# Layer norm, linear attention and top-2 mixture-of-experts feed-forward block

A Trainium2 kernel in raw Bass, and a series of changes to it. Each change is traced through the code, then its result is given.

The kernel normalises 2048 tokens on the Vector engine, transposes them on the Tensor engine into `XNT`, and from there computes router logits and the query, key and value projections. For each of four batches the Scalar and GpSimd engines form the feature maps `PK` and `PQ`, the Tensor engine sums key-value products, and the Vector engine masks them per head into `KVD` and divides numerators by denominators. Routing builds one-hot tables whose product gives each of 39 tiles its token rows, a comparison with `base` gives each tile its expert, and GpSimd then gathers rows, three tiles in flight, while the Tensor engine runs gate, up and down matmuls in 13 turns. Results are scattered to `expert_rows`, loaded back and added to the attention output. Each engine has its own program, the eight PSUM banks are shared by hand, and counting semaphores order every hand-over.

## The inputs

The reference program's inputs, by name, type and shape:

~~~text
L0_attn_x: float32 [4, 512, 128]
L0_attn_w_qkv: float32 [384, 128]
L0_attn_w_out: float32 [128, 128]
L0_attn_b_out: float32 [128]
L0_ffn_router_w: float32 [8, 128]
L0_ffn_gate_w: float32 [8, 512, 128]
L0_ffn_up_w: float32 [8, 512, 128]
L0_ffn_down_w: float32 [8, 128, 512]
~~~

## The kernel

This version passes the check below.

~~~python
from contextlib import ExitStack
import numpy as np
import concourse.bass as bass
from concourse import mybir
F32 = mybir.dt.float32
F16 = mybir.dt.float16
I32 = mybir.dt.int32
U32 = mybir.dt.uint32
ALU = mybir.AluOpType
ACT = mybir.ActivationFunctionType
AX_X = mybir.AxisListType.X
P = 128
D = 128
NBATCH, SEQ = 4, 512
T = NBATCH * SEQ
NT = T // P
TPB = SEQ // P
H, HD = 16, 8
E, I = 8, 512
IC = I // P
TOP = 2
NS = (TOP * T + E * (P - 1)) // P
RING = 3
NR = NS // RING
NWORD = RING + 2
assert NR * RING == NS
LN_EPS, Z_EPS = 1e-5, 1e-6
TAKEN = 1e30
NO_ROW = 2 * TOP * T
_SIZES = dict(ident=P, upper=P, ones=P, prefix=P, total=E, rev=E, tiles=NS, lanes=P, steps=NT,
              below=E * E, code=TOP * NT, heads=D)
COL, _at = {}, 0
for _name, _n in _SIZES.items():
    COL[_name] = (_at, _at + _n)
    _at += _n
NCONST = _at
WARM = 4
def constants():
    c = np.zeros((P, NCONST), np.float32)
    p = np.arange(P)
    def put(name, value):
        c[:, COL[name][0]:COL[name][1]] = value
    put("ident", np.eye(P))
    put("upper", p[:, None] < p[None, :])
    put("ones", 1.0)
    tile, expert = p // E, p % E
    put("prefix", (expert[:, None] == expert) & (tile[:, None] < tile))
    put("total", expert[:, None] == np.arange(E))
    put("rev", E - np.arange(E))
    put("tiles", np.arange(NS))
    put("lanes", p)
    put("steps", P * np.arange(NT))
    put("below", (np.arange(E)[None, :] < np.arange(E)[:, None]).reshape(-1))
    token = P * np.arange(NT)[None, :] + p[:, None] + 1
    put("code", np.concatenate([-token, token], 1))
    put("heads", (p[:, None] // HD) == (p[None, :] // HD))
    return c
def moe_attention_block(nc, x, wqkv, wout, bout, router, gate, up, down, const, out):
    with ExitStack() as ctx:
        def sb(name, shape, dt=F32):
            return ctx.enter_context(nc.sbuf_tensor(name, shape, dt))
        def sem(name):
            return ctx.enter_context(nc.semaphore(name))
        bank = [ctx.enter_context(nc.psum_tensor(f"bank{n}", [P, 512], F32)) for n in range(8)]
        xn_rows = nc.dram_tensor("xn_rows", (T, D), F32, kind="Internal").ap()
        expert_rows = nc.dram_tensor("expert_rows", (TOP * T, D), F32, kind="Internal").ap()
        X = sb("X", [P, NT, D])
        XN = sb("XN", [P, NT, D])
        XNT = sb("XNT", [P, T])
        Wqkv = sb("Wqkv", [P, 3 * D])
        Wout = sb("Wout", [P, D])
        Bout = sb("Bout", [P, D])
        Wr = sb("Wr", [P, E])
        Wg = sb("Wg", [P, E * I])
        Wu = sb("Wu", [P, E * I])
        Wd = sb("Wd", [P, E * I])
        K = sb("K", [P, NCONST])
        stats = sb("stats", [P, NT, 6])
        mv = sb("mv", [P, NT, 2])
        var = sb("var", [P, NT])
        std = sb("std", [P, NT])
        rstd = sb("rstd", [P, NT])
        newt = sb("newt", [P, NT])
        rs = sb("rs", [P, NT])
        ek = sb("ek", [P, 2, SEQ])
        rk = sb("rk", [P, 2, SEQ])
        eq = sb("eq", [P, 2, SEQ])
        rq = sb("rq", [P, 2, SEQ])
        PK = sb("PK", [P, NBATCH, SEQ])
        PQ = sb("PQ", [P, NBATCH, SEQ])
        V1 = sb("V1", [P, NT, D + 1])
        KVD = sb("KVD", [P, NBATCH, 2, D])
        eps = sb("eps", [P, 1])
        den = sb("den", [P, 2, SEQ])
        OT = sb("OT", [P, 2, SEQ])
        XB = sb("XB", [P, NT, D])
        top = sb("top", [P, TOP, NT])
        L2 = sb("L2", [P, NT, E])
        Ls = sb("Ls", [P, NT, E])
        Ex = sb("Ex", [P, NT, E])
        ssum = sb("ssum", [P, NT])
        rsum = sb("rsum", [P, NT])
        Pr = sb("Pr", [P, NT, E])
        cand = sb("cand", [P, NT, E])
        mark = sb("mark", [P, NT])
        OH = sb("OH", [P, TOP, NT, E])
        M16 = sb("M16", [P, NT * E], F16)
        psum2 = sb("psum2", [P, NT])
        WT = sb("WT", [P, TOP, NT, E])
        WTs = sb("WTs", [P, NT, E])
        upper16 = sb("upper16", [P, P], F16)
        ones16 = sb("ones16", [P, P], F16)
        prefix16 = sb("prefix16", [P, P], F16)
        total16 = sb("total16", [P, E], F16)
        tot16 = sb("tot16", [P, P], F16)
        cnt = sb("cnt", [P, E])
        gt = sb("gt", [P, E, NT])
        ntile = sb("ntile", [P, E])
        basep = sb("basep", [P, E, E])
        base = sb("base", [P, E])
        slot = sb("slot", [P, NT, E])
        pos = sb("pos", [P, TOP, NT])
        posi = sb("posi", [P, TOP * NT], I32)
        hilo = sb("hilo", [P, 2, TOP * NT], I32)
        hilo16 = sb("hilo16", [P, 2, TOP * NT], F16)
        tiles16 = sb("tiles16", [P, NS, TOP * NT], F16)
        lanes16 = sb("lanes16", [P, P, TOP * NT], F16)
        code16 = sb("code16", [P, TOP * NT], F16)
        OHcode = sb("OHcode", [P, NS, TOP * NT], F16)
        OHlo = sb("OHlo", [P, P, TOP * NT], F16)
        code = sb("code_of_slot", [P, NS])
        row1 = sb("row1", [P, NS])
        second = sb("second", [P, NS])
        pad = sb("pad", [P, NS])
        IDX = sb("IDX", [P, NS, 2], U32)
        ge = sb("ge", [P, NS, E])
        eid = sb("eid", [P, NS + 2])
        words = sb("words", [P, NR])
        word = sb("word", [P, NR], I32)
        sumw = sb("sumw", [P, E])
        meanw = sb("meanw", [P, E])
        scale = sb("scale", [P, NS])
        gidx = sb("gidx", [P, RING, 1], U32)
        sidx = sb("sidx", [P, RING, 1], U32)
        XG = sb("XG", [P, RING, D])
        XGT = sb("XGT", [P, RING, P])
        SG = sb("SG", [P, I])
        HG = sb("HG", [P, I])
        HT = sb("HT", [P, I])
        Y = sb("Y", [P, RING, D])
        Y01 = sb("Y01", [P, TOP, NT, D])
        def k_(name, n=None):
            a, b = COL[name]
            return K[:, a:b]
        def over_tiles(ap, n=NT):
            return ap.unsqueeze(1).to_broadcast([P, n, E])
        def over_experts(ap, n=NT):
            return ap.unsqueeze(2).to_broadcast([P, n, E])
        x_loaded = [sem(f"x_loaded{q}") for q in range(NBATCH)]
        const_loaded = sem("const_loaded")
        attn_weights_loaded = sem("attn_weights_loaded")
        gate_loaded = sem("gate_loaded")
        up_loaded = sem("up_loaded")
        down_loaded = sem("down_loaded")
        dve_step = sem("dve_step")
        var_ready = sem("var_ready")
        std_ready = sem("std_ready")
        xn_ready = sem("xn_ready")
        xn_stored = sem("xn_stored")
        xt_made = sem("xt_made")
        xt_copied = sem("xt_copied")
        consts16 = sem("consts16")
        logits_made = sem("logits_made")
        shifted = sem("shifted")
        exp_ready = sem("exp_ready")
        chosen = sem("chosen")
        tot_made = sem("tot_made")
        tot_copied = sem("tot_copied")
        rank_made = sem("rank_made")
        weights_ready = sem("weights_ready")
        sumw_made = sem("sumw_made")
        tables_ready = sem("tables_ready")
        onehot_ready = sem("onehot_ready")
        code_made = sem("code_made")
        index_ready = sem("index_ready")
        word_ready = sem("word_ready")
        mean_step = sem("mean_step")
        den_made = sem("den_made")
        den_taken = sem("den_taken")
        inverted = sem("inverted")
        eps_ready = sem("eps_ready")
        k_made = sem("k_made")
        v_made = sem("v_made")
        q_made = sem("q_made")
        k_taken = sem("k_taken")
        negative = sem("negative")
        k_terms = sem("k_terms")
        q_terms = sem("q_terms")
        v_taken = sem("v_taken")
        q_taken = sem("q_taken")
        phik_ready = sem("phik_ready")
        phiq_ready = sem("phiq_ready")
        v_ones = sem("v_ones")
        kv_made = sem("kv_made")
        kv_ready = sem("kv_ready")
        num_made = sem("num_made")
        o_ready = sem("o_ready")
        proj_made = sem("proj_made")
        proj_added = sem("proj_added")
        xb_ready = sem("xb_ready")
        gathered = [sem(f"gathered{r}") for r in range(RING)]
        scattered = [sem(f"scattered{r}") for r in range(RING)]
        indices_copied = sem("indices_copied")
        xgt_made = sem("xgt_made")
        xgt_copied = sem("xgt_copied")
        gate_made = sem("gate_made")
        up_made = sem("up_made")
        silu_ready = sem("silu_ready")
        hidden_ready = sem("hidden_ready")
        ht_made = sem("ht_made")
        ht_copied = sem("ht_copied")
        y_made = sem("y_made")
        y_ready = sem("y_ready")
        first_loaded = [sem(f"first_loaded{q}") for q in range(NBATCH)]
        second_loaded = [sem(f"second_loaded{q}") for q in range(NBATCH)]
        final_step = sem("final_step")
        final_ready = sem("final_ready")
        out_stored = sem("out_stored")
        x_d = x.rearrange("(q c p) d -> q p c d", p=P, c=TPB)
        xn_d = xn_rows.rearrange("(q c p) d -> q p c d", p=P, c=TPB)
        er_d = expert_rows.rearrange("(k q c p) d -> k q p c d", k=TOP, p=P, c=TPB)
        out_d = out.rearrange("(q c p) d -> q p c d", p=P, c=TPB)
        def quarter(buf, q):
            return buf[:, q * TPB:(q + 1) * TPB, :]
        def turn_bank(q):
            return bank[6 + q % 2]
        def kv_bank(b):
            return bank[5][:, b * (D + 1):(b + 1) * (D + 1)] if b < 3 else bank[2][:, 0:D + 1]
        def num_bank(b):
            return bank[(7, 4)[b % 2]]
        def den_bank(b):
            return bank[(6, 0)[b % 2]]
        def proj_bank(b):
            return bank[(1, 2)[b % 2]]
        block = ctx.enter_context(nc.Block())
        @block.sync
        def _(sp):
            for q in range(0, NBATCH, 2):
                sp.dma_start(quarter(X, q), x_d[q]).then_inc(x_loaded[q], 16)
            sp.dma_start(Wr[:], router).then_inc(attn_weights_loaded, 16)
            sp.dma_start(Wqkv[:], wqkv).then_inc(attn_weights_loaded, 16)
            sp.dma_start(Wout[:], wout).then_inc(attn_weights_loaded, 16)
            sp.dma_start(Bout[:], bout.partition_broadcast(P)).then_inc(attn_weights_loaded, 16)
            sp.dma_start(Wg[:], gate).then_inc(gate_loaded, 16)
            sp.dma_start(Wu[:], up).then_inc(up_loaded, 16)
            sp.dma_start(Wd[:], down).then_inc(down_loaded, 16)
            for r in range(RING):
                sp.wait_ge(scattered[r], 16 * NR)
            for q in range(NBATCH):
                sp.dma_start(quarter(Y01[:, 0], q), er_d[0, q]).then_inc(first_loaded[q], 16)
            for q in range(NBATCH):
                sp.wait_ge(final_ready, q + 1)
                sp.dma_start(out_d[q], quarter(X, q)).then_inc(out_stored, 16)
            sp.wait_ge(out_stored, 16 * NBATCH)
        @block.scalar
        def _(act):
            for q in range(1, NBATCH, 2):
                act.dma_start(quarter(X, q), x_d[q]).then_inc(x_loaded[q], 16)
            act.dma_start(K[:], const).then_inc(const_loaded, 16)
            act.wait_ge(var_ready, 1)
            nc.scalar.activation(std[:], var[:], ACT.Sqrt).then_inc(std_ready, 1)
            for q in range(NBATCH):
                act.wait_ge(xt_made, q + 1)
                nc.scalar.copy(XNT[:, q * SEQ:(q + 1) * SEQ], turn_bank(q)[:]).then_inc(xt_copied, 1)
                act.wait_ge(xn_ready, (q + 1) * TPB)
                act.dma_start(xn_d[q], quarter(XN, q)).then_inc(xn_stored, 16)
            taken = [0]
            def phi_terms(source, ez, rz, done, done_value, b):
                if b >= 2:
                    act.wait_ge(done_value, b - 1)
                nc.scalar.activation(ez[:, b % 2], source, ACT.Relu, scale=-1.0).then_inc(negative, 1)
                taken[0] += 1
                nc.scalar.activation(rz[:, b % 2], source, ACT.Relu).then_inc(done[0], 1)
                act.wait_ge(negative, taken[0])
                nc.scalar.activation(ez[:, b % 2], ez[:, b % 2], ACT.Exp, scale=-1.0).then_inc(done[1], 1)
            for b in range(NBATCH):
                act.wait_ge(k_made, b + 1)
                phi_terms(bank[0][:], ek, rk, (k_taken, k_terms), phik_ready, b)
                act.wait_ge(v_made, b + 1)
                nc.scalar.copy(V1[:, b * TPB:(b + 1) * TPB, 0:D],
                               bank[1][:].rearrange("p (c d) -> p c d", d=D)).then_inc(v_taken, 1)
                act.wait_ge(q_made, b + 1)
                phi_terms(bank[2][:], eq, rq, (q_taken, q_terms), phiq_ready, b)
                if b == 0:
                    act.wait_ge(shifted, 1)
                    nc.scalar.activation(Ex[:], Ls[:], ACT.Exp).then_inc(exp_ready, 1)
            nc.scalar.preload_act_table(ACT.Silu)
            act.wait_ge(eps_ready, 1)
            for b in range(NBATCH):
                act.wait_ge(den_made, b + 1)
                if b >= 2:
                    act.wait_ge(o_ready, b - 1)
                nc.scalar.activation(den[:, b % 2], den_bank(b)[:], ACT.Identity,
                                     bias=eps[:]).then_inc(den_taken, 1)
            def activate(s, first=False):
                act.wait_ge(gate_made, s + 1)
                if not first:
                    act.wait_ge(hidden_ready, s)
                nc.scalar.activation(SG[:], bank[0][:], ACT.Silu).then_inc(silu_ready, 1)
                act.wait_ge(ht_made, s + 1)
                if not first:
                    act.wait_ge(y_made, s)
                nc.scalar.copy(HT[:], bank[2][:]).then_inc(ht_copied, 1)
            activate(0, first=True)
            with act.Fori(1, NS) as s:
                activate(s)
            for q in range(NBATCH):
                if q == 0:
                    for r in range(RING):
                        act.wait_ge(scattered[r], 16 * NR)
                act.dma_start(quarter(Y01[:, 1], q), er_d[1, q]).then_inc(second_loaded[q], 16)
        @block.gpsimd
        def _(pool):
            nc.gpsimd.memset(V1[:, :, D:D + 1], 1.0).then_inc(v_ones, 1)
            nc.gpsimd.memset(eps[:], Z_EPS).then_inc(eps_ready, 1)
            pool.wait_ge(const_loaded, 16)
            nc.gpsimd.tensor_copy(upper16[:], k_("upper"))
            nc.gpsimd.tensor_copy(ones16[:], k_("ones"))
            nc.gpsimd.tensor_copy(prefix16[:], k_("prefix"))
            nc.gpsimd.tensor_copy(total16[:], k_("total")).then_inc(consts16, 1)
            pool.wait_ge(consts16, 1)
            for q in range(NBATCH):
                pool.wait_ge(x_loaded[q], 16)
            pool.wait_ge(attn_weights_loaded, 64)
            nc.gpsimd.tensor_tensor(XB[:], X[:], Bout[:].unsqueeze(1).to_broadcast([P, NT, D]),
                                    ALU.add).then_inc(xb_ready, 1)
            def phi(b):
                for terms, ez, rz, to, done in ((k_terms, ek, rk, PK, phik_ready),
                                                (q_terms, eq, rq, PQ, phiq_ready)):
                    pool.wait_ge(terms, b + 1)
                    nc.gpsimd.tensor_tensor(to[:, b], ez[:, b % 2], rz[:, b % 2], ALU.add).then_inc(done, 1)
            for b in range(NBATCH):
                phi(b)
            pool.wait_ge(index_ready, 1)
            pool.wait_ge(xn_stored, 16 * NBATCH)
            def gather(r, tile):
                nc.gpsimd.tensor_copy(gidx[:, r], IDX[:, tile, 0:1]).then_inc(indices_copied, 1)
                pool.wait_ge(indices_copied, 1)
                nc.gpsimd.indirect_dma_start(
                    XG[:, r], None, xn_rows, bass.IndirectOffsetOnAxis(gidx[:, r], 0)).then_inc(gathered[r], 16)
                pool.sem_clear(indices_copied)
            def scatter(r, tile):
                nc.gpsimd.tensor_copy(sidx[:, r], IDX[:, tile, 1:2]).then_inc(indices_copied, 1)
                pool.wait_ge(indices_copied, 1)
                nc.gpsimd.indirect_dma_start(
                    expert_rows, bass.IndirectOffsetOnAxis(sidx[:, r], 0), Y[:, r], None,
                    bounds_check=TOP * T - 1, oob_is_err=False).then_inc(scattered[r], 16)
                pool.sem_clear(indices_copied)
            for r in range(RING):
                gather(r, slice(r, r + 1))
            with pool.Fori(0, NR - 1) as i:
                for r in range(RING):
                    s = i * RING + r
                    pool.wait_ge(xgt_made, s + 1)
                    gather(r, bass.ds(s + RING, 1))
                    pool.wait_ge(y_ready, s + 1)
                    scatter(r, bass.ds(s, 1))
            for r in range(RING):
                s = NS - RING + r
                pool.wait_ge(y_ready, s + 1)
                scatter(r, slice(s, s + 1))
            for r in range(RING):
                pool.wait_ge(scattered[r], 16 * NR)
        @block.vector
        def _(dve):
            steps = [0]
            def step(ins):
                steps[0] += 1
                ins.then_inc(dve_step, 1)
                dve.wait_ge(dve_step, steps[0])
            v = nc.vector
            for q in range(NBATCH):
                dve.wait_ge(x_loaded[q], 16)
                for t in range(q * TPB, (q + 1) * TPB):
                    last = v.bn_stats(stats[:, t], X[:, t])
            step(last)
            for t in range(NT):
                last = v.bn_aggr(mv[:, t], stats[:, t])
            step(last)
            v.tensor_scalar(var[:], mv[:, :, 1], LN_EPS, None, ALU.add).then_inc(var_ready, 1)
            dve.wait_ge(std_ready, 1)
            step(v.reciprocal(rstd[:], std[:]))
            step(v.tensor_tensor(newt[:], rstd[:], rstd[:], ALU.mult))
            step(v.tensor_tensor(newt[:], newt[:], var[:], ALU.mult))
            step(v.tensor_scalar(newt[:], newt[:], -0.5, 1.5, ALU.mult, ALU.add))
            step(v.tensor_tensor(rs[:], rstd[:], newt[:], ALU.mult))
            for t in range(NT):
                v.tensor_scalar(XN[:, t], X[:, t], mv[:, t, 0:1], rs[:, t:t + 1],
                                ALU.subtract, ALU.mult).then_inc(xn_ready, 1)
            dve.wait_ge(const_loaded, 16)
            v.tensor_copy(tiles16[:], k_("tiles").unsqueeze(2).to_broadcast([P, NS, TOP * NT]))
            v.tensor_copy(code16[:], k_("code"))
            v.tensor_copy(lanes16[:], k_("lanes").unsqueeze(2).to_broadcast(
                [P, P, TOP * NT])).then_inc(tables_ready, 1)
            dve.wait_ge(logits_made, NBATCH)
            L = bank[3][:, 0:NT * E].rearrange("p (t e) -> p t e", e=E)
            step(v.tensor_reduce(top[:, 0], L, AX_X, ALU.max))
            def choose(k, logits):
                step(v.tensor_tensor(cand[:], logits, over_experts(top[:, k]), ALU.is_ge))
                step(v.tensor_tensor(cand[:], cand[:], over_tiles(k_("rev")), ALU.mult))
                step(v.tensor_reduce(mark[:], cand[:], AX_X, ALU.max))
                step(v.tensor_tensor(OH[:, k], over_tiles(k_("rev")), over_experts(mark[:]), ALU.is_equal))
            choose(0, L)
            step(v.scalar_tensor_tensor(L2[:], OH[:, 0], -TAKEN, L, ALU.mult, ALU.add))
            step(v.tensor_reduce(top[:, 1], L2[:], AX_X, ALU.max))
            choose(1, L2[:])
            v.tensor_tensor(M16[:].rearrange("p (t e) -> p t e", e=E), OH[:, 0], OH[:, 1],
                            ALU.add).then_inc(chosen, 1)
            v.tensor_tensor(Ls[:], L, over_experts(top[:, 0]), ALU.subtract).then_inc(shifted, 1)
            dve.wait_ge(tot_made, 1)
            v.tensor_copy(tot16[:], bank[7][:, 256:384]).then_inc(tot_copied, 1)
            dve.wait_ge(exp_ready, 1)
            step(v.tensor_reduce(ssum[:], Ex[:], AX_X, ALU.add))
            step(v.reciprocal(rsum[:], ssum[:]))
            step(v.tensor_tensor(Pr[:], Ex[:], over_experts(rsum[:]), ALU.mult))
            step(v.tensor_tensor(WT[:], OH[:], Pr[:].unsqueeze(1).to_broadcast([P, TOP, NT, E]), ALU.mult))
            step(v.tensor_tensor(WTs[:], WT[:, 0], WT[:, 1], ALU.add))
            step(v.tensor_reduce(psum2[:], WTs[:], AX_X, ALU.add))
            step(v.reciprocal(psum2[:], psum2[:]))
            v.tensor_tensor(WTs[:], WTs[:], over_experts(psum2[:]), ALU.mult).then_inc(weights_ready, 1)
            dve.wait_ge(rank_made, 1)
            v.tensor_copy(cnt[:], bank[4][:, P:P + E])
            step(v.tensor_tensor(gt[:], bank[4][:, P:P + E].unsqueeze(2).to_broadcast([P, E, NT]),
                                 k_("steps").unsqueeze(1).to_broadcast([P, E, NT]), ALU.is_gt))
            step(v.tensor_reduce(ntile[:], gt[:], AX_X, ALU.add))
            step(v.tensor_tensor(basep[:], ntile[:].unsqueeze(1).to_broadcast([P, E, E]),
                                 k_("below").rearrange("p (a b) -> p a b", b=E), ALU.mult))
            step(v.tensor_reduce(base[:], basep[:], AX_X, ALU.add))
            step(v.scalar_tensor_tensor(slot[:], over_tiles(base[:]), float(P),
                                        bank[4][:, 0:P].rearrange("p (t e) -> p t e", e=E),
                                        ALU.mult, ALU.add))
            step(v.tensor_tensor(WT[:], OH[:], slot[:].unsqueeze(1).to_broadcast([P, TOP, NT, E]), ALU.mult))
            step(v.tensor_reduce(pos[:], WT[:], AX_X, ALU.add))
            step(v.tensor_copy(posi[:], pos[:].rearrange("p k t -> p (k t)")))
            v.tensor_scalar(hilo[:, 0], posi[:], 7, None, ALU.arith_shift_right)
            step(v.tensor_scalar(hilo[:, 1], posi[:], P - 1, None, ALU.bitwise_and))
            step(v.tensor_copy(hilo16[:], hilo[:]))
            dve.wait_ge(tables_ready, 1)
            step(v.tensor_tensor(OHcode[:], tiles16[:], hilo16[:, 0:1].to_broadcast([P, NS, TOP * NT]),
                                 ALU.is_equal))
            v.tensor_tensor(OHcode[:], OHcode[:], code16[:].unsqueeze(1).to_broadcast([P, NS, TOP * NT]),
                            ALU.mult)
            v.tensor_tensor(OHlo[:], lanes16[:], hilo16[:, 1:2].to_broadcast([P, P, TOP * NT]),
                            ALU.is_equal).then_inc(onehot_ready, 1)
            def mean_weight(j):
                if j == 0:
                    dve.wait_ge(sumw_made, 1)
                    v.tensor_reduce(sumw[:], bank[7][:, 0:NT * E].rearrange("p (t e) -> p e t", e=E),
                                    AX_X, ALU.add).then_inc(mean_step, 1)
                    return
                dve.wait_ge(mean_step, j)
                if j == 1:
                    ins = v.tensor_scalar(cnt[:], cnt[:], 1.0, None, ALU.max)
                elif j == 2:
                    ins = v.reciprocal(cnt[:], cnt[:])
                elif j == 3:
                    ins = v.tensor_tensor(meanw[:], sumw[:], cnt[:], ALU.mult)
                elif j == 4:
                    ins = v.tensor_scalar(eid[:, 1:NS + 1], eid[:, 1:NS + 1], -1.0, float(E), ALU.mult, ALU.add)
                elif j == 5:
                    ins = v.tensor_tensor(ge[:], over_tiles(k_("rev"), NS), over_experts(eid[:, 1:NS + 1], NS),
                                          ALU.is_equal)
                elif j == 6:
                    ins = v.tensor_tensor(ge[:], ge[:], over_tiles(meanw[:], NS), ALU.mult)
                else:
                    ins = v.tensor_reduce(scale[:], ge[:], AX_X, ALU.add)
                ins.then_inc(mean_step, 1)
            def kv_blocks(b):
                dve.wait_ge(kv_made, max(b, NBATCH - 2) + 1)
                kv = kv_bank(b)
                v.tensor_tensor(KVD[:, b, 0], kv[:, 0:D], k_("heads"), ALU.mult)
                v.tensor_tensor(KVD[:, b, 1], kv[:, D:D + 1].to_broadcast([P, D]), k_("heads"),
                                ALU.mult).then_inc(kv_ready, 1)
            for b in range(NBATCH):
                kv_blocks(b)
            mean_weight(0)
            dve.wait_ge(code_made, 1)
            step(v.tensor_copy(code[:], bank[3][:, P:P + NS]))
            step(v.scalar_tensor_tensor(row1[:], code[:], -1.0, code[:], ALU.mult, ALU.max))
            v.tensor_scalar(IDX[:, :, 0], row1[:], -1.0, 0.0, ALU.add, ALU.max)
            v.tensor_scalar(second[:], code[:], 0.0, float(T), ALU.is_gt, ALU.mult)
            step(v.tensor_scalar(pad[:], code[:], 0.0, float(NO_ROW), ALU.is_equal, ALU.mult))
            step(v.scalar_tensor_tensor(row1[:], row1[:], -1.0, second[:], ALU.add, ALU.add))
            v.tensor_tensor(IDX[:, :, 1], row1[:], pad[:], ALU.add).then_inc(index_ready, 1)
            step(v.tensor_tensor(ge[:], k_("tiles").unsqueeze(2).to_broadcast([P, NS, E]),
                                 over_tiles(base[:], NS), ALU.is_ge))
            step(v.memset(eid[:], 0.0))
            step(v.tensor_reduce(eid[:, 1:NS + 1], ge[:], AX_X, ALU.add))
            step(v.tensor_scalar(eid[:, 1:NS + 1], eid[:, 1:NS + 1], -1.0, None, ALU.add))
            def nth(m):
                return eid[:, m:m + (NR - 1) * RING + 1:RING]
            step(v.tensor_copy(words[:], nth(NWORD - 1)))
            for m in range(NWORD - 2, -1, -1):
                step(v.scalar_tensor_tensor(words[:], words[:], float(E), nth(m), ALU.mult, ALU.add))
            v.tensor_copy(word[:], words[:]).then_inc(word_ready, 1)
            def divide(b):
                dve.wait_ge(den_taken, b + 1)
                v.reciprocal(den[:, b % 2], den[:, b % 2]).then_inc(inverted, 1)
                mean_weight(2 * b + 1)
                dve.wait_ge(inverted, b + 1)
                dve.wait_ge(num_made, b + 1)
                if b >= 2:
                    dve.wait_ge(proj_made, b - 1)
                v.tensor_tensor(OT[:, b % 2], num_bank(b)[:], den[:, b % 2], ALU.mult).then_inc(o_ready, 1)
                if b + 1 < NBATCH:
                    mean_weight(2 * b + 2)
            def add_projection(b):
                if b == 0:
                    dve.wait_ge(xb_ready, 1)
                dve.wait_ge(proj_made, b + 1)
                v.tensor_tensor(quarter(X, b), quarter(XB, b),
                                proj_bank(b)[:].rearrange("p (c d) -> p c d", d=D),
                                ALU.add).then_inc(proj_added, 1)
            for b in range(NBATCH):
                divide(b)
                if b:
                    add_projection(b - 1)
            add_projection(NBATCH - 1)
            def rows_copied(n, s):
                dve.wait_ge(xgt_made, s + 1)
                v.tensor_copy(XGT[:, n], bank[3][:, 0:P]).then_inc(xgt_copied, 1)
            def hidden(s, first=False):
                dve.wait_ge(silu_ready, s + 1)
                dve.wait_ge(up_made, s + 1)
                if not first:
                    dve.wait_ge(ht_made, s)
                v.tensor_tensor(HG[:], SG[:], bank[1][:], ALU.mult).then_inc(hidden_ready, 1)
            def result(r, s, turn, tile):
                dve.wait_ge(y_made, s + 1)
                if turn is not None:
                    dve.wait_ge(scattered[r], turn * 16)
                v.tensor_scalar(Y[:, r], bank[4][:, 0:D], scale[:, tile], None,
                                ALU.mult).then_inc(y_ready, 1)
            def turn(i, first=False, last=False):
                for r in range(RING):
                    s = i * RING + r
                    if not last or r + 2 < RING:
                        rows_copied((r + 2) % RING, s + 2)
                    if not last or r + 1 < RING:
                        hidden(s + 1)
                    result(r, s, None if first else i,
                           slice(s, s + 1) if first or last else bass.ds(s, 1))
            rows_copied(0, 0)
            rows_copied(1, 1)
            dve.wait_ge(mean_step, NT // 2)
            hidden(0, first=True)
            turn(0, first=True)
            with dve.Fori(1, NR - 1) as i:
                turn(i)
            turn(NR - 1, last=True)
            for q in range(NBATCH):
                dve.wait_ge(first_loaded[q], 16)
                v.tensor_tensor(quarter(X, q), quarter(X, q), quarter(Y01[:, 0], q),
                                ALU.add).then_inc(final_step, 1)
                dve.wait_ge(final_step, q + 1)
                dve.wait_ge(second_loaded[q], 16)
                v.tensor_tensor(quarter(X, q), quarter(X, q), quarter(Y01[:, 1], q),
                                ALU.add).then_inc(final_ready, 1)
        @block.tensor
        def _(pe):
            mm, tp = nc.tensor.matmul, nc.tensor.transpose
            ident = k_("ident")
            pe.wait_ge(const_loaded, 16)
            for _ in range(WARM):
                mm(bank[7][:], ident, K[:, 0:512], start=True, stop=True)
            def turn_in(q):
                if q >= 2:
                    pe.wait_ge(xt_copied, q - 1)
                for c in range(TPB):
                    t = q * TPB + c
                    pe.wait_ge(xn_ready, t + 1)
                    last = tp(turn_bank(q)[:, c * P:(c + 1) * P], XN[:, t], ident)
                last.then_inc(xt_made, 1)
            def logits(q):
                pe.wait_ge(attn_weights_loaded, 64)
                pe.wait_ge(xt_copied, q + 1)
                for t in range(q * TPB, (q + 1) * TPB):
                    last = mm(bank[3][:, t * E:(t + 1) * E], XNT[:, t * P:(t + 1) * P], Wr[:],
                              start=True, stop=True)
                last.then_inc(logits_made, 1)
            def project(b, n):
                if n == 0:
                    if b:
                        pe.wait_ge(q_taken, b)
                    mm(bank[2][:], Wqkv[:, 0:D], XNT[:, b * SEQ:(b + 1) * SEQ],
                       start=True, stop=True).then_inc(q_made, 1)
                    return
                taken, made = ((k_taken, k_made), (v_taken, v_made))[n - 1]
                if b:
                    pe.wait_ge(taken, b)
                for c in range(TPB):
                    t = b * TPB + c
                    last = mm(bank[n - 1][:, c * P:(c + 1) * P], XNT[:, t * P:(t + 1) * P],
                              Wqkv[:, n * D:(n + 1) * D], start=True, stop=True)
                last.then_inc(made, 1)
            def kv_sum(b):
                pe.wait_ge(phik_ready, b + 1)
                pe.wait_ge(v_taken, b + 1)
                if b == 0:
                    pe.wait_ge(v_ones, 1)
                if b == NBATCH - 1:
                    pe.wait_ge(q_taken, NBATCH)
                for c in range(TPB):
                    last = mm(kv_bank(b), PK[:, b, c * P:(c + 1) * P], V1[:, b * TPB + c],
                              start=(c == 0), stop=(c == TPB - 1))
                last.then_inc(kv_made, 1)
            turn_in(0)
            turn_in(1)
            logits(0)
            turn_in(2)
            project(0, 1)
            logits(1)
            turn_in(3)
            project(0, 2)
            logits(2)
            project(0, 0)
            logits(3)
            project(1, 1)
            pe.wait_ge(chosen, 1)
            pe.wait_ge(consts16, 1)
            mm(bank[7][:, 256:384], M16[:], ones16[:], start=True, stop=True).then_inc(tot_made, 1)
            mm(bank[4][:, 0:P], upper16[:], M16[:], start=True, stop=False)
            project(1, 2)
            pe.wait_ge(tot_copied, 1)
            mm(bank[4][:, 0:P], tot16[:], prefix16[:], start=False, stop=True)
            mm(bank[4][:, P:P + E], tot16[:], total16[:], start=True, stop=True).then_inc(rank_made, 1)
            project(1, 0)
            kv_sum(0)
            project(2, 1)
            project(2, 2)
            project(2, 0)
            pe.wait_ge(weights_ready, 1)
            mm(bank[7][:, 0:NT * E], k_("ones"), WTs[:].rearrange("p t e -> p (t e)"),
               start=True, stop=True).then_inc(sumw_made, 1)
            kv_sum(1)
            project(3, 1)
            project(3, 2)
            project(3, 0)
            kv_sum(2)
            kv_sum(3)
            pe.wait_ge(onehot_ready, 1)
            for c in range(TOP * NT):
                last = mm(bank[3][:, P:P + NS], OHlo[:, :, c], OHcode[:, :, c],
                          start=(c == 0), stop=(c == TOP * NT - 1))
            last.then_inc(code_made, 1)
            def divide(b):
                pe.wait_ge(kv_ready, NBATCH)
                pe.wait_ge(phiq_ready, b + 1)
                if b == 0:
                    pe.wait_ge(mean_step, 1)
                if b >= 2:
                    pe.wait_ge(o_ready, b - 1)
                mm(den_bank(b)[:], KVD[:, b, 1], PQ[:, b], start=True, stop=True).then_inc(den_made, 1)
                mm(num_bank(b)[:], KVD[:, b, 0], PQ[:, b], start=True, stop=True).then_inc(num_made, 1)
            def project_out(b):
                pe.wait_ge(o_ready, b + 1)
                if b >= 2:
                    pe.wait_ge(proj_added, b - 1)
                for c in range(TPB):
                    last = mm(proj_bank(b)[:, c * P:(c + 1) * P], OT[:, b % 2, c * P:(c + 1) * P],
                              Wout[:], start=True, stop=True)
                last.then_inc(proj_made, 1)
            divide(0)
            divide(1)
            for b in range(NBATCH):
                project_out(b)
                if b + 2 < NBATCH:
                    divide(b + 2)
            def rows_turned(r, s, turn, first=False):
                pe.wait_ge(gathered[r], turn * 16 + 16)
                if not first:
                    pe.wait_ge(xgt_copied, s)
                tp(bank[3][:, 0:P], XG[:, r], ident).then_inc(xgt_made, 1)
            def gate_up(made, taken, n, weights, r, s, e, first=False):
                pe.wait_ge(xgt_copied, s + 1)
                if not first:
                    pe.wait_ge(taken, s)
                mm(bank[n][:], XGT[:, r], weights[:, bass.ds(e * I, I)],
                   start=True, stop=True).then_inc(made, 1)
            def hidden_turned(s, first):
                pe.wait_ge(hidden_ready, s + 1)
                if not first:
                    pe.wait_ge(ht_copied, s)
                for c in range(IC):
                    last = tp(bank[2][:, c * P:(c + 1) * P], HG[:, c * P:(c + 1) * P], ident)
                last.then_inc(ht_made, 1)
            def lower(s, e, first=False):
                pe.wait_ge(ht_copied, s + 1)
                if not first:
                    pe.wait_ge(y_ready, s)
                for c in range(IC):
                    last = mm(bank[4][:, 0:D], HT[:, c * P:(c + 1) * P],
                              Wd[:, bass.ds(e * I + c * D, D)], start=(c == 0), stop=(c == IC - 1))
                last.then_inc(y_made, 1)
            def experts_of(n):
                w = pe.value_load(word[0:1, n], min_val=0, max_val=E ** NWORD - 1)
                return [(w // E ** m) % E for m in range(NWORD)]
            pe.wait_ge(proj_added, NBATCH)
            pe.wait_ge(word_ready, 1)
            pe.wait_ge(gate_loaded, 16)
            pe.wait_ge(up_loaded, 16)
            pe.wait_ge(down_loaded, 16)
            rows_turned(0, 0, 0, first=True)
            rows_turned(1, 1, 0)
            def turn(i, first=False, last=False):
                ids = experts_of(slice(i, i + 1) if first or last else bass.ds(i, 1))
                if first:
                    gate_up(gate_made, silu_ready, 0, Wg, 0, 0, ids[1], first=True)
                    gate_up(up_made, hidden_ready, 1, Wu, 0, 0, ids[1], first=True)
                else:
                    rows_turned(1, i * RING + 1, i)
                    lower(i * RING - 1, ids[0])
                for r in range(RING):
                    s = i * RING + r
                    ahead = (r + 1) % RING
                    more = not last or r + 1 < RING
                    if more:
                        gate_up(gate_made, silu_ready, 0, Wg, ahead, s + 1, ids[r + 2])
                    hidden_turned(s, first and r == 0)
                    if more:
                        gate_up(up_made, hidden_ready, 1, Wu, ahead, s + 1, ids[r + 2])
                    if r + 1 < RING and (not last or r + 2 < RING):
                        rows_turned((r + 2) % RING, s + 2, i + (r + 2) // RING)
                    if last or r + 1 < RING:
                        lower(s, ids[r + 1], first and r == 0)
            turn(0, first=True)
            with pe.Fori(1, NR - 1) as i:
                turn(i)
            turn(NR - 1, last=True)
def kernel(L0_attn_x, L0_attn_w_qkv, L0_attn_w_out, L0_attn_b_out, L0_ffn_router_w, L0_ffn_gate_w,
           L0_ffn_up_w, L0_ffn_down_w):
    import concourse.bacc as bacc
    from concourse.bass_utils import run_bass_kernel_spmd
    def laid(a, shape=None):
        a = np.ascontiguousarray(a)
        return a if shape is None else a.reshape(shape)
    arrays = dict(
        x=laid(L0_attn_x, (T, D)),
        wqkv=laid(np.asarray(L0_attn_w_qkv).T),
        wout=laid(np.asarray(L0_attn_w_out).T),
        bout=laid(L0_attn_b_out),
        router=laid(np.asarray(L0_ffn_router_w).T),
        gate=laid(np.asarray(L0_ffn_gate_w).transpose(2, 0, 1), (D, E * I)),
        up=laid(np.asarray(L0_ffn_up_w).transpose(2, 0, 1), (D, E * I)),
        down=laid(np.asarray(L0_ffn_down_w).reshape(E, D, IC, P).transpose(3, 0, 2, 1), (P, E * I)),
        const=constants(),
    )
    nc = bacc.Bacc("TRN2", target_bir_lowering=False, num_devices=1)
    args = [nc.dram_tensor(name, a.shape, F32, kind="ExternalInput").ap() for name, a in arrays.items()]
    out = nc.dram_tensor("out", (T, D), F32, kind="ExternalOutput").ap()
    moe_attention_block(nc, *args, out)
    r = run_bass_kernel_spmd(nc, [arrays], core_ids=[0])
    return r.results[0]["out"].reshape(NBATCH, SEQ, D)
~~~

## The check

Each version is built for the chip and then run in the instruction-level simulator with its race detector on. The run must end, and the outputs must be finite and agree with the reference within bounds. A version can fail by a data race (a PSUM bank conflict among them), a semaphore race, a deadlock, NaN or inf, wrong values, a read of memory that it has not written, or a refusal by the build. The simulator fills memory that was never written with NaN and refuses most reads of bytes that still belong to an earlier tile.

## Change 1, to the kernel above

~~~diff
--- before.py
+++ after.py
@@ -476,7 +476,7 @@
                     ins = v.tensor_reduce(scale[:], ge[:], AX_X, ALU.add)
                 ins.then_inc(mean_step, 1)
             def kv_blocks(b):
-                dve.wait_ge(kv_made, max(b, NBATCH - 2) + 1)
+                dve.wait_ge(kv_made, b + 1)
                 kv = kv_bank(b)
                 v.tensor_tensor(KVD[:, b, 0], kv[:, 0:D], k_("heads"), ALU.mult)
                 v.tensor_tensor(KVD[:, b, 1], kv[:, D:D + 1].to_broadcast([P, D]), k_("heads"),
~~~

The change lowers the wait in `kv_blocks` from `max(b, NBATCH - 2) + 1` to `b + 1`, so each batch's block is masked as soon as its own sum is counted. Two things are to be checked: whether the Vector engine's reads of `bank[5]` stay apart in time from the later `kv_sum` matmuls into that bank, and whether `kv_made` at `b + 1` implies that `kv_bank(b)` is complete.

`kv_bank(b)` puts batches 0, 1 and 2 in columns 0:129, 129:258 and 258:387 of `bank[5]`, and batch 3 in `bank[2]`. With the new line `kv_blocks(0)` reads `bank[5]` once `kv_made` is 1, which counts `kv_sum(0)` alone. `kv_sum(1)` waits for `phik_ready` and `v_taken` at 2. The last Vector signal ahead of it, `weights_ready`, is raised before the Vector engine enters `kv_blocks`. Its four matmuls write columns 129:258 on all 128 partitions, so they and the read of `bank[5]` have no order in either direction. The Trainium skill, "PSUM — Partial Sum Buffer", states that two engines on one bank and quadrant collide even at disjoint columns. The pair is a race.

`kv_made` is raised by the last of four matmuls, and matmuls complete in program order, so `b + 1` does mean that `kv_bank(b)` holds its full sum. The value is ready while the bank is still being written, and `kv_blocks(1)` stands in the same position against `kv_sum(2)`.

Verdict: it fails with a data race.

Result: the version failed with a data race.

~~~text
PsumBankConflict: PSUM bank conflict (core 0): DVE READ(bank5) and the earlier PE WRITE(bank5) both use PSUM bank 5, partitions 0-31, and nothing orders them: the earlier instruction is PE instruction #76 and engine DVE is only synchronized with PE instructions through #62. Two engines may not access one 2048-byte PSUM bank within the same 32-partition quadrant at the same time, reads included and whether or not their bytes overlap (here partitions 0-127 on PE and 0-127 on DVE): the bank is one single-ported RAM per partition and the hardware does not arbitrate. On trn2 the NEFF runs to completion and NRT reports TRAINIUM_NC_ERROR_TYPE_PSUM_COLLISION (NRT_EXEC_COMPLETED_WITH_ERR, code 1004), a colliding read can return corrupted data and a colliding Activation or DVE write is mostly dropped; measured for every pairing of a PE write, an Activation read or write and a DVE read or write in one block, clean across quadrants and across banks. Order the two with a semaphore wait, or put them on different banks. (neuron-cc's scheduler fences such pairs, in a pass concourse does not run; Tile serializes the accesses to each PSUM bank.)
[cut]
~~~

## Change 2, to the kernel above

~~~diff
--- before.py
+++ after.py
@@ -205,6 +205,8 @@
         kv_ready = sem("kv_ready")
         num_made = sem("num_made")
         o_ready = sem("o_ready")
+        ot_made = sem("ot_made")
+        ot_copied = sem("ot_copied")
         proj_made = sem("proj_made")
         proj_added = sem("proj_added")
         xb_ready = sem("xb_ready")
@@ -233,9 +235,9 @@
         def quarter(buf, q):
             return buf[:, q * TPB:(q + 1) * TPB, :]
         def turn_bank(q):
-            return bank[6 + q % 2]
+            return bank[4 + q]
         def kv_bank(b):
-            return bank[5][:, b * (D + 1):(b + 1) * (D + 1)] if b < 3 else bank[2][:, 0:D + 1]
+            return bank[(5, 0)[b // 2]][:, b % 2 * (D + 1):(b % 2 + 1) * (D + 1)]
         def num_bank(b):
             return bank[(7, 4)[b % 2]]
         def den_bank(b):
~~~

The change declares two semaphores, gives each quarter its own `turn_bank` in banks 4 to 7, and moves `kv_bank` for the last two batches into `bank[0]`. Two things are to be checked: whether `kv_sum(2)` writes `bank[0]` only after the last `phi_terms` reads of keys there, and whether `kv_blocks(2)` and the `kv_sum(3)` matmuls never use `bank[0]` at the same time.

`project(3, 1)` writes the batch 3 keys over all 512 columns of `bank[0]` and raises `k_made` to 4. Behind it on the Tensor queue stand `project(3, 2)`, `project(3, 0)` and `kv_sum(2)`, and `kv_bank(2)` is now columns 0:129 of `bank[0]`. Their waits are `v_taken`, `q_taken` and `phik_ready`, each at 3, and all of these count work on batches 0 to 2. The Scalar engine starts its batch 3 key activations only after its batch 2 query activations, and `k_taken` reaches 4 with the second of them. Every wait ahead of `kv_sum(2)` can therefore be met while those keys are unread. Its matmuls overwrite columns 0:129 of them, unordered against the `Relu` reads of `bank[0]`.

`kv_blocks(2)` waits for `kv_made` at 3, while `kv_sum(3)` writes columns 129:258 of that bank behind waits on `phik_ready`, `v_taken` and `q_taken`, so this pair races too. It comes later, because `phik_ready` at 4 follows from the batch 3 key activations themselves.

Verdict: it fails with a data race.

Result: the version failed with a data race.

~~~text
PsumBankConflict: PSUM bank conflict (core 0): Activation READ(bank0) and the earlier PE WRITE(bank0) both use PSUM bank 0, partitions 0-31, and nothing orders them: the earlier instruction is PE instruction #89 and engine Activation is only synchronized with PE instructions through #80. Two engines may not access one 2048-byte PSUM bank within the same 32-partition quadrant at the same time, reads included and whether or not their bytes overlap (here partitions 0-127 on PE and 0-127 on Activation): the bank is one single-ported RAM per partition and the hardware does not arbitrate. On trn2 the NEFF runs to completion and NRT reports TRAINIUM_NC_ERROR_TYPE_PSUM_COLLISION (NRT_EXEC_COMPLETED_WITH_ERR, code 1004), a colliding read can return corrupted data and a colliding Activation or DVE write is mostly dropped; measured for every pairing of a PE write, an Activation read or write and a DVE read or write in one block, clean across quadrants and across banks. Order the two with a semaphore wait, or put them on different banks. (neuron-cc's scheduler fences such pairs, in a pass concourse does not run; Tile serializes the accesses to each PSUM bank.)
[cut]
~~~

## Change 3, to the kernel above

This one passes the check and is taken as given; a later change starts from it.

~~~diff
--- before.py
+++ after.py
@@ -28,7 +28,7 @@
 TAKEN = 1e30
 NO_ROW = 2 * TOP * T
 _SIZES = dict(ident=P, upper=P, ones=P, prefix=P, total=E, rev=E, tiles=NS, lanes=P, steps=NT,
-              below=E * E, code=TOP * NT, heads=D)
+              below=E * E, code=TOP * NT, heads=D, headsel=H)
 COL, _at = {}, 0
 for _name, _n in _SIZES.items():
     COL[_name] = (_at, _at + _n)
@@ -54,6 +54,7 @@
     token = P * np.arange(NT)[None, :] + p[:, None] + 1
     put("code", np.concatenate([-token, token], 1))
     put("heads", (p[:, None] // HD) == (p[None, :] // HD))
+    put("headsel", (p[:, None] // HD) == np.arange(H))
     return c
 def moe_attention_block(nc, x, wqkv, wout, bout, router, gate, up, down, const, out):
     with ExitStack() as ctx:
~~~

## Change 4, to the kernel above

~~~diff
--- before.py
+++ after.py
@@ -322,7 +322,6 @@
         @block.gpsimd
         def _(pool):
             nc.gpsimd.memset(V1[:, :, D:D + 1], 1.0).then_inc(v_ones, 1)
-            nc.gpsimd.memset(eps[:], Z_EPS).then_inc(eps_ready, 1)
             pool.wait_ge(const_loaded, 16)
             nc.gpsimd.tensor_copy(upper16[:], k_("upper"))
             nc.gpsimd.tensor_copy(ones16[:], k_("ones"))
@@ -452,6 +451,25 @@
                             ALU.mult)
             v.tensor_tensor(OHlo[:], lanes16[:], hilo16[:, 1:2].to_broadcast([P, P, TOP * NT]),
                             ALU.is_equal).then_inc(onehot_ready, 1)
+            dve.wait_ge(code_made, 1)
+            step(v.tensor_copy(code[:], bank[3][:, P:P + NS]))
+            step(v.scalar_tensor_tensor(row1[:], code[:], -1.0, code[:], ALU.mult, ALU.max))
+            v.tensor_scalar(IDX[:, :, 0], row1[:], -1.0, 0.0, ALU.add, ALU.max)
+            v.tensor_scalar(second[:], code[:], 0.0, float(T), ALU.is_gt, ALU.mult)
+            step(v.tensor_scalar(pad[:], code[:], 0.0, float(NO_ROW), ALU.is_equal, ALU.mult))
+            step(v.scalar_tensor_tensor(row1[:], row1[:], -1.0, second[:], ALU.add, ALU.add))
+            v.tensor_tensor(IDX[:, :, 1], row1[:], pad[:], ALU.add).then_inc(index_ready, 1)
+            step(v.tensor_tensor(ge[:], k_("tiles").unsqueeze(2).to_broadcast([P, NS, E]),
+                                 over_tiles(base[:], NS), ALU.is_ge))
+            step(v.memset(eid[:], 0.0))
+            step(v.tensor_reduce(eid[:, 1:NS + 1], ge[:], AX_X, ALU.add))
+            step(v.tensor_scalar(eid[:, 1:NS + 1], eid[:, 1:NS + 1], -1.0, None, ALU.add))
+            def nth(m):
+                return eid[:, m:m + (NR - 1) * RING + 1:RING]
+            step(v.tensor_copy(words[:], nth(NWORD - 1)))
+            for m in range(NWORD - 2, -1, -1):
+                step(v.scalar_tensor_tensor(words[:], words[:], float(E), nth(m), ALU.mult, ALU.add))
+            v.tensor_copy(word[:], words[:]).then_inc(word_ready, 1)
             def mean_weight(j):
                 if j == 0:
                     dve.wait_ge(sumw_made, 1)
~~~

The change removes the GpSimd memset of `eps` with its `eps_ready` increment, and inserts a copy of the index and `word` computation before `mean_weight`, keeping the original. Two things are to be checked: whether `eps` is written and `eps_ready` reaches 1 before the `den` activations, and whether the second pass over `IDX` and `word` is ordered against readers released by the first `index_ready` and `word_ready`.

The removed line wrote `Z_EPS` into `eps` and carried the `eps_ready` increment, while `act.wait_ge(eps_ready, 1)` still stands ahead of the `den` activations. The count stays 0, so the Scalar engine stops there and the Vector engine stops at `dve.wait_ge(den_taken, b + 1)` in `divide(0)`. The Vector queue gets to `divide(0)` only after the second index pass, so a fault inside that pass is met before this stall.

The first pass raises `index_ready` to 1. The Pool engine, with `xn_stored` at 64, then runs its first `gather`, whose `tensor_copy` reads `IDX`. Before its second pass the Vector engine waits on `kv_made`, `sumw_made`, `code_made` and its own `dve_step`. The latest Pool work behind these is a `phi` addition, and the `phi` additions precede the gathers. Its second write of `IDX[:, :, 0]` is therefore unordered against that read. `word` is safe, because the Tensor engine first waits for `proj_added` at 4, raised after both passes. The rewritten indices are equal, so this pair changes no value; the stall would still stop the run.

Verdict: it fails with a data race.

Result: the version failed with a data race.

~~~text
RaceCondition: Single-core race (core 0)
WRITE(IDX) without proper synchronization with prior op READ(IDX) which is Pool instruction #20, but this WRITE is only synchronized with Pool instructions through #18.
Prior Instruction I-225 :  PL TensorCopy wait:S[xn_stored]>=64 out=[dt.uint32@gidx_set:[[3, 128], [1, 1]]] in=[dt.uint32@IDX_set:[[78, 128], [1, 1]]]  update:S[indices_copied]++1
Current Instruction I-563 : DVE TensorScalarPtr wait:S[dve_step]>=51 out=[dt.uint32@IDX_set:[[78, 128], [2, 39]]] in=[dt.float32@row1_set:[[39, 128], [1, 39]], -1, 0] op0=AluOpType.add reverse0=False op1=AluOpType.max reverse1=False apply_transpose=False is_tensor_scalar_addr=False is_scalar_tensor_tensor=False is_tensor_tensor_scan=False negate_second_output=False 
~~~

## Change 5, to the kernel above

~~~diff
--- before.py
+++ after.py
@@ -552,7 +552,7 @@
                            slice(s, s + 1) if first or last else bass.ds(s, 1))
             rows_copied(0, 0)
             rows_copied(1, 1)
-            dve.wait_ge(mean_step, NT // 2)
+            dve.wait_ge(mean_step, 7)
             hidden(0, first=True)
             turn(0, first=True)
             with dve.Fori(1, NR - 1) as i:
@@ -574,8 +574,6 @@
             for _ in range(WARM):
                 mm(bank[7][:], ident, K[:, 0:512], start=True, stop=True)
             def turn_in(q):
-                if q >= 2:
-                    pe.wait_ge(xt_copied, q - 1)
                 for c in range(TPB):
                     t = q * TPB + c
                     pe.wait_ge(xn_ready, t + 1)
@@ -608,23 +606,22 @@
                 pe.wait_ge(v_taken, b + 1)
                 if b == 0:
                     pe.wait_ge(v_ones, 1)
-                if b == NBATCH - 1:
-                    pe.wait_ge(q_taken, NBATCH)
+                if b >= 2:
+                    pe.wait_ge(k_taken, NBATCH)
                 for c in range(TPB):
                     last = mm(kv_bank(b), PK[:, b, c * P:(c + 1) * P], V1[:, b * TPB + c],
                               start=(c == 0), stop=(c == TPB - 1))
                 last.then_inc(kv_made, 1)
             turn_in(0)
             turn_in(1)
+            turn_in(2)
             logits(0)
-            turn_in(2)
+            turn_in(3)
+            for q in range(1, NBATCH):
+                logits(q)
             project(0, 1)
-            logits(1)
-            turn_in(3)
             project(0, 2)
-            logits(2)
             project(0, 0)
-            logits(3)
             project(1, 1)
             pe.wait_ge(chosen, 1)
             pe.wait_ge(consts16, 1)
~~~

The change lowers the final `mean_step` wait to 7, drops the `xt_copied` wait in `turn_in`, replaces the `q_taken` wait in `kv_sum` with one on `k_taken`, and reorders the early Tensor work. Two things are to be checked: whether `turn_in(2)` and `turn_in(3)` write their `turn_bank` only after its earlier copy into `XNT`, and whether `kv_sum(3)` writes `bank[2]` only after its last query reads.

`turn_bank(q)` is `bank[6 + q % 2]`, so quarters 0 and 2 share `bank[6]`, and quarters 1 and 3 share `bank[7]`. The Scalar engine copies quarter `q` into `XNT` once `xt_made` is `q + 1` and then raises `xt_copied`. The Tensor queue now runs `turn_in(0)`, `turn_in(1)` and `turn_in(2)` in a row, and the wait inside them is `pe.wait_ge(xn_ready, t + 1)`, a count of Vector tiles. Twelve such tiles let `turn_in(2)` fill `bank[6]` while the copy of quarter 0, released at `xt_made` 1, is still pending. The read and the write of `bank[6]` are unordered, and the copy can take quarter 2 for quarter 0. `turn_in(3)` follows `logits(0)`, which waits for one copy, while `bank[7]` needs two.

`kv_sum(3)` writes `bank[2]` after `phik_ready`, `v_taken` and `k_taken` at 4. The Scalar queue reads the batch 3 queries from `bank[2]` after those key and value reads, so this is a second race. It stands behind all `logits` and `project` work, and `bank[6]` is reached first.

Verdict: it fails with a data race.

Result: the version failed with a data race.

~~~text
PsumBankConflict: PSUM bank conflict (core 0): Activation READ(bank6) and the earlier PE WRITE(bank6) both use PSUM bank 6, partitions 0-31, and nothing orders them: the earlier instruction is PE instruction #16 and engine Activation is only synchronized with PE instructions through #8. Two engines may not access one 2048-byte PSUM bank within the same 32-partition quadrant at the same time, reads included and whether or not their bytes overlap (here partitions 0-127 on PE and 0-127 on Activation): the bank is one single-ported RAM per partition and the hardware does not arbitrate. On trn2 the NEFF runs to completion and NRT reports TRAINIUM_NC_ERROR_TYPE_PSUM_COLLISION (NRT_EXEC_COMPLETED_WITH_ERR, code 1004), a colliding read can return corrupted data and a colliding Activation or DVE write is mostly dropped; measured for every pairing of a PE write, an Activation read or write and a DVE read or write in one block, clean across quadrants and across banks. Order the two with a semaphore wait, or put them on different banks. (neuron-cc's scheduler fences such pairs, in a pass concourse does not run; Tile serializes the accesses to each PSUM bank.)
[cut]
~~~

## Change 6, on top of change 3

~~~diff
--- before.py
+++ after.py
@@ -28,13 +28,14 @@
 TAKEN = 1e30
 NO_ROW = 2 * TOP * T
 _SIZES = dict(ident=P, upper=P, ones=P, prefix=P, total=E, rev=E, tiles=NS, lanes=P, steps=NT,
-              below=E * E, code=TOP * NT, heads=D, headsel=H)
+              below=E * E, code=TOP * NT, heads=D, headsel=H, experts=E, powers=NWORD)
 COL, _at = {}, 0
 for _name, _n in _SIZES.items():
     COL[_name] = (_at, _at + _n)
     _at += _n
 NCONST = _at
-WARM = 4
+WARM = 2
+FILL = 2
 def constants():
     c = np.zeros((P, NCONST), np.float32)
     p = np.arange(P)
@@ -55,6 +56,8 @@
     put("code", np.concatenate([-token, token], 1))
     put("heads", (p[:, None] // HD) == (p[None, :] // HD))
     put("headsel", (p[:, None] // HD) == np.arange(H))
+    put("experts", np.arange(E))
+    put("powers", E ** np.arange(NWORD))
     return c
 def moe_attention_block(nc, x, wqkv, wout, bout, router, gate, up, down, const, out):
     with ExitStack() as ctx:
~~~

The change appends constant tables `experts` and `powers` to `_SIZES` and fills them, lowers `WARM` from 4 to 2, and defines `FILL = 2`. Two things are to be checked: whether the widened `K` keeps every earlier `COL` range in place and matches the `const` array, and whether no later result depends on how many warm-up matmuls write `bank[7]`.

`experts=E` and `powers=NWORD` follow `headsel`, which ends at column 951 in the version it starts from. They take 951:959 and 959:964, and every earlier range stays where it was. `np.arange(E)` has 8 values, and `E ** np.arange(NWORD)` has 5, from 1 to 4096, with `NWORD` bound above `_SIZES`. `NCONST` is 964 for both `c` and `K`, so the load copies equal shapes. The 13 floats add 52 bytes per partition to SBUF tensors that total under 199 KiB, against about 208 KiB usable.

The warm-up matmuls write `bank[7][:]` with `start=True, stop=True` and carry no increment, so no `wait_ge` threshold counts them. The next writer of `bank[7]` is `turn_in(1)`, whose four transposes of 128 columns cover all 512. The Trainium skill, "TensorE: Matmul & The Clock Gate", states that matmuls start and complete in program order, so the transposes land last, and the Scalar copy waits for `xt_made` at 2. Two or four products leave the same bank behind, and `FILL = 2` only binds a name.

Verdict: it passes the check.

Result: the version passed the check.
